# A change to a kernel

A Trainium2 kernel in Tile. Each change is traced through the code before it is run; then its result is given, and at the end why.

## The inputs

From the reference program:

~~~python
kernel_name = 'mk_macaron_d1_jaxref_r4_5a853a'
_drawn_inputs = setup_inputs
def setup_inputs(seed: int=0):
    np.random.seed(seed)
    _w = jnp.asarray
    def _L0_attn_setup():
        import jax, jax.numpy as jnp
        import numpy as np
        B, S, D, H = (2, 512, 256, 16)
        HD = D // H
        key = jax.random.key(seed)
        ks = jax.random.split(key, 5)
        return {'x': jax.random.normal(ks[0], (B, S, D), dtype=jnp.float32), 'qkv_w': jax.random.normal(ks[1], (3 * D, D), dtype=jnp.float32) * (1.0 / np.sqrt(D)), 'qkv_b': jax.random.normal(ks[2], (3 * D,), dtype=jnp.float32) * 0.02, 'proj_w': jax.random.normal(ks[3], (D, D), dtype=jnp.float32) * (1.0 / np.sqrt(D)), 'proj_b': jax.random.normal(ks[4], (D,), dtype=jnp.float32) * 0.02}
    _L0_attn_in = _L0_attn_setup()
    def _L0_ffn_setup():
        import jax, jax.numpy as jnp
        import numpy as np
        TOP_K = 4
        CAP_FACTOR = 4
        def swiglu(x, w1, w2, w3):
            return jax.nn.silu(x @ w1) * (x @ w3) @ w2
        key = jax.random.key(seed)
        ks = jax.random.split(key, 8)
        B, S, D, H, E = (2, 512, 256, 128, 32)
        Hs = 2 * H
        sd = lambda *sh: 1.0 / np.sqrt(sh[-2])
        x = jax.random.normal(ks[0], (B, S, D), dtype=jnp.float32)
        Wg = jax.random.normal(ks[1], (D, E), dtype=jnp.float32) * (1.0 / np.sqrt(D))
        W1 = jax.random.normal(ks[2], (E, D, H), dtype=jnp.float32) * (1.0 / np.sqrt(D))
        W3 = jax.random.normal(ks[3], (E, D, H), dtype=jnp.float32) * (1.0 / np.sqrt(D))
        W2 = jax.random.normal(ks[4], (E, H, D), dtype=jnp.float32) * (1.0 / np.sqrt(H))
        Ws1 = jax.random.normal(ks[5], (D, Hs), dtype=jnp.float32) * (1.0 / np.sqrt(D))
        Ws3 = jax.random.normal(ks[6], (D, Hs), dtype=jnp.float32) * (1.0 / np.sqrt(D))
        Ws2 = jax.random.normal(ks[7], (Hs, D), dtype=jnp.float32) * (1.0 / np.sqrt(Hs))
        return {'x': x, 'Wg': Wg, 'W1': W1, 'W2': W2, 'W3': W3, 'Ws1': Ws1, 'Ws2': Ws2, 'Ws3': Ws3}
    _L0_ffn_in = _L0_ffn_setup()
    _d = {'L0_attn_x': _L0_attn_in['x'], 'L0_attn_qkv_w': _L0_attn_in['qkv_w'], 'L0_attn_qkv_b': _L0_attn_in['qkv_b'], 'L0_attn_proj_w': _L0_attn_in['proj_w'], 'L0_attn_proj_b': _L0_attn_in['proj_b'], 'L0_ffn_Wg': _L0_ffn_in['Wg'], 'L0_ffn_W1': _L0_ffn_in['W1'], 'L0_ffn_W2': _L0_ffn_in['W2'], 'L0_ffn_W3': _L0_ffn_in['W3'], 'L0_ffn_Ws1': _L0_ffn_in['Ws1'], 'L0_ffn_Ws2': _L0_ffn_in['Ws2'], 'L0_ffn_Ws3': _L0_ffn_in['Ws3']}
    _x0 = _d['L0_attn_x']
    _d['L0_attn_x'] = jax.random.normal(jax.random.fold_in(jax.random.key(seed), 1), (1, 4096, 256), dtype=_x0.dtype)
    del _x0
    return _d
def setup_inputs(seed=0):
    import zlib
    import numpy as np
    out = dict(_drawn_inputs(seed))
    spreads = {}
    factors = {'L0_attn_proj_b': 3.162}
    for name, (base, spread) in spreads.items():
        noise = np.random.default_rng([zlib.crc32(name.encode()), seed]).standard_normal(out[name].shape)
        drawn = base * np.exp(spread * noise) if base else spread * noise
        out[name] = jnp.asarray(drawn.astype(out[name].dtype))
    for name, factor in factors.items():
        out[name] = (out[name] * factor).astype(out[name].dtype)
    return out
~~~

## The kernel

This version passes the check below. Parts that the changes do not touch are left out, as marked.

~~~python
from contextlib import ExitStack
import concourse.bass as bass
import concourse.tile as tile
from concourse import mybir
from concourse._compat import with_exitstack
from concourse.bass_isa import ReduceOp
from concourse.masks import make_identity, make_upper_triangular
F32 = mybir.dt.float32
I32 = mybir.dt.int32
U32 = mybir.dt.uint32
AF = mybir.ActivationFunctionType
ALU = mybir.AluOpType
AX = mybir.AxisListType
PSUM = bass.MemoryType.PSUM
DRAM = bass.MemoryType.DRAM
P = 128
T = 4096
D = 256
NT = T // P
NC = D // P
EPS = 1e-5
NH = 16
HD = 16
HP = 32
NG = NH * HP // P
HG = NH // NG
HV = HD + 1
QB = 512
QT = QB // P
NQB = T // QB
SCALE = 0.25
SAFE = 60.0
E = 32
K = 4
H = 128
HS = 256
CAP = 4 * T * K // E
S0 = 512
LOW = 256
BO = 128
NOV = 24
NOVMAX = 112
NSLOT = E * S0 + NOVMAX * BO
CLEARED = E * S0 + NOV * BO
LATER = (3, 4, 5, 6)
PIECES = 24
RW = D + 2 * K
KR = K + 1
BIG = float(1 << 20)
ORDERED = {getattr(mybir.EngineType, n) for n in ("PE", "Activation", "DVE", "SP")}
@with_exitstack
def kernel_body(
    ctx: ExitStack,
    tc: tile.TileContext,
    x: bass.AP,
    wqkv: bass.AP,
    bqk: bass.AP,
    bv: bass.AP,
    wproj: bass.AP,
    bproj: bass.AP,
    wg: bass.AP,
    wexp: bass.AP,
    ws13: bass.AP,
    ws2: bass.AP,
    out: bass.AP,
):
    nc = tc.nc
    const = ctx.enter_context(tc.tile_pool(name="const", bufs=1))
    dram = ctx.enter_context(tc.tile_pool(name="dram", bufs=1, space=DRAM))
    x_in = x.rearrange("b (t p) d -> p (b t) d", p=P)
    x_out = out.rearrange("b (t p) d -> p (b t) d", p=P)
    xgs = [dram.tile([NSLOT + P, RW], F32, name=f"xg{i}") for i in range(2)]
    ys = dram.tile([NSLOT + T * KR, D], F32, name="ys")
    by_token = ys[NSLOT:, :].rearrange("(t p k) d -> p t k d", p=P, k=KR)
    x1 = dram.tile([T, D], F32, name="x1")
    x1_at = x1[:].rearrange("(t p) d -> p t d", p=P)
    xTd = dram.tile([len(LATER), P, NC * QB], F32, name="xTd")
    qd = dram.tile([NQB, NG // 2, 2 * HG, HV, QB], F32, name="qd")
    ident = const.tile([P, P], F32, name="ident")
    make_identity(nc, ident[:])
    before = const.tile([P, P], F32, name="before")
    make_upper_triangular(nc, before[:], val=1.0, diag=False)
    ones = const.tile([P, P], F32, name="ones")
    nc.gpsimd.memset(ones[:], 1.0)
    def iota(name, shape, pattern, base, step):
        t = const.tile(shape, F32, name=name)
        nc.gpsimd.iota(
            t[:], pattern, base=base, channel_multiplier=step, allow_small_or_imprecise_dtypes=True
        )
        return t
# ... lines 91 to 95 left out
    first = const.tile([P, E], F32, name="first")
    nc.vector.tensor_scalar(first[:], iota_e[:], float(S0), None, ALU.mult)
    zeros = const.tile([P, RW], F32, name="zeros")
    nc.vector.memset(zeros[:], 0.0)
    wg_sb = const.tile([P, NC, E], F32, name="wg_sb")
    nc.scalar.dma_start(wg_sb[:], wg.rearrange("(c p) e -> p c e", p=P))
    ws13_sb = const.tile([P, NC, 2 * HS], F32, name="ws13_sb")
    nc.scalar.dma_start(ws13_sb[:], ws13.rearrange("(c p) h -> p c h", p=P))
    ws2_sb = const.tile([P, HS // P, D], F32, name="ws2_sb")
    nc.scalar.dma_start(ws2_sb[:], ws2.rearrange("(c p) d -> p c d", p=P))
    wproj_sb = const.tile([P, NG // 2, D], F32, name="wproj_sb")
# ... lines 107 to 113 left out
    bqk_sb = const.tile([P, 2 * NG], F32, name="bqk_sb")
    nc.scalar.dma_start(bqk_sb[:], bqk)
    def normalize(pool, xt, xn, n, on_act=False):
        mv = pool.tile([P, n, 2], F32, tag="mv", name="mv")
        for i in range(n):
            st = pool.tile([P, 6], F32, tag="st", name="st")
            nc.vector.bn_stats(st[:], xt[:, i, :])
            nc.vector.bn_aggr(mv[:, i, :], st[:])
        ve = pool.tile([P, n], F32, tag="ve", name="ve")
        nc.vector.tensor_scalar(ve[:], mv[:, :, 1], EPS, None, ALU.add)
        r = pool.tile([P, n], F32, tag="r", name="r")
        r2 = pool.tile([P, n], F32, tag="r2", name="r2")
        nc.vector.tensor_scalar(
            r2[:].bitcast(I32), ve[:].bitcast(I32), 1, None, ALU.arith_shift_right
        )
        nc.vector.tensor_scalar(
            r[:].bitcast(I32), r2[:].bitcast(I32), -1.0, float(0x5F3759DF), ALU.mult, ALU.add
        )
        for _ in range(3):
            nc.vector.scalar_tensor_tensor(r2[:], r[:], -0.5, r[:], ALU.mult, ALU.mult)
            nc.vector.tensor_mul(r2[:], r2[:], ve[:])
            nc.vector.scalar_tensor_tensor(r[:], r2[:], 1.5, r[:], ALU.add, ALU.mult)
        yield
        if on_act:
            nc.vector.scalar_tensor_tensor(r2[:], mv[:, :, 0], -1.0, r[:], ALU.mult, ALU.mult)
        for i in range(n):
            if on_act:
                nc.scalar.activation(
                    xn[i], xt[:, i, :], AF.Identity, bias=r2[:, i : i + 1], scale=r[:, i : i + 1]
                )
            else:
                nc.vector.tensor_scalar(
                    xn[i], xt[:, i, :], mv[:, i, 0:1], r[:, i : i + 1], ALU.subtract, ALU.mult
                )
    def turned(pm, xn, n, xT, copy):
        for c in range(NC):
            for i0 in range(0, n, QT):
                tp = pm.tile([P, QB], F32, tag="m", name="tp")
                for i in range(QT):
                    nc.tensor.transpose(
                        tp[:, i * P : (i + 1) * P], xn[i0 + i][:, c * P : (c + 1) * P], ident[:]
                    )
                copy(xT[:, c, i0 * P : (i0 + QT) * P], tp[:])
                yield
    class Layer:
        def __init__(self, index, keep, n, copy):
            self.index, self.n, self.copy = index, n, copy
            self.xg = xgs[index]
            self.nch = NT // n
            self.wk = keep.tile([P, NT, K], F32, name=f"wk{index}")
            self.sidx = keep.tile([P, NT, K], I32, name=f"sidx{index}")
            for name, m in (("count", E), ("held", E), ("total", 1), ("shift", E)):
                t = keep.tile([P, m], F32, name=f"{name}{index}")
                nc.vector.memset(t[:], 0.0)
                setattr(self, name, t)
            self.given = keep.tile([P, 3, self.nch, E], F32, name=f"given{index}")
        def route(self, ch, xt, pool, pm):
            n, t0 = self.n, ch * self.n
            count, held, total, shift = self.count, self.held, self.total, self.shift
            chunk = slice(t0, t0 + n)
            shape = [P, n, E]
            def tile(shape, name, dtype=F32, bufs=1):
                return pool.tile(shape, dtype, tag=name, name=name, bufs=bufs)
            def over_e(a):
                return a.unsqueeze(2).to_broadcast(shape)
            def over_t(a):
                return a.unsqueeze(1).to_broadcast(shape)
            xr = tile([P, n, RW], "xr", bufs=3 if self.index == 0 else 2)
            xT = tile([P, NC, n * P], "xT", bufs=self.nch if self.index == 0 else 1)
            self.xT = xT
            rows = [xr[:, i, 0:D] for i in range(n)]
            yield from normalize(pool, xt, rows, n, on_act=self.index == 0)
            yield
            yield from turned(pm, rows, n, xT, self.copy)
            lg = pm.tile([P, n, E], F32, tag="m", name="lg")
            for t in range(n):
# ... lines 190 to 201 left out
            nc.scalar.activation(sc[:], sc[:], AF.Exp)
            yield
            den = tile([P, n], "den_e")
            nc.vector.tensor_reduce(den[:], sc[:], AX.X, ALU.add)
            nc.vector.reciprocal(den[:], den[:])
            nc.vector.tensor_tensor(sc[:], sc[:], over_e(den[:]), ALU.mult)
            top = tile([P, n, 8], "top")
            idx = tile([P, n, 8], "idx", U32)
            for t in range(n):
                nc.vector.max(top[:, t, :], sc[:, t, :])
                nc.vector.max_index(idx[:, t, :], top[:, t, :], sc[:, t, :])
            nc.vector.tensor_scalar(
                xr[:, :, D + K :], iota_y[:, :n, :], float(t0 * P * KR), None, ALU.add
            )
            idxf = xr[:, :, D : D + K]
            nc.vector.tensor_copy(idxf, idx[:, :, 0:K])
            yield
            hot = [tile(shape, f"hot{k}") for k in range(K)]
            mask = tile(shape, "mask")
# ... lines 221 to 226 left out
            nc.vector.tensor_add(mask[:], mask[:], hot[3][:])
            yield
            pos_ps = pm.tile([P, 2, n, E], F32, tag="m", name="pos_ps")
            for i, lhs in ((0, ones), (1, before)):
# ... lines 231 to 243 left out
            nc.vector.tensor_add(pos[:], cum[:, 0:n, :], pos_ps[:, 1])
            yield
            need = tile([P, E], "need")
            nc.vector.tensor_scalar(need[:], count[:], float(BO - 1 - S0), 0.0, ALU.add, ALU.max)
            needi = tile([P, E], "needi", I32)
            nc.vector.tensor_copy(needi[:], need[:])
            nc.vector.tensor_scalar(
# ... lines 251 to 270 left out
            over = tile(shape, "over")
            nc.vector.tensor_scalar(over[:], pos[:], float(CAP), BIG, ALU.is_ge, ALU.mult)
            nc.vector.tensor_tensor(over[:], over[:], over_t(first[:]), ALU.add)
            step = tile(shape, "step")
            nc.vector.scalar_tensor_tensor(
                step[:], pos[:], float(S0), over_t(behind[:]), ALU.is_ge, ALU.mult
            )
            nc.vector.tensor_add(over[:], over[:], step[:])
            nc.vector.tensor_tensor(step[:], pos[:], over_t(full[:]), ALU.is_ge)
            nc.vector.tensor_tensor(step[:], step[:], over_t(anew[:]), ALU.mult)
            nc.vector.tensor_add(over[:], over[:], step[:])
            nc.vector.tensor_add(pos[:], pos[:], over[:])
            nc.vector.tensor_scalar(full[:], number, 0.0, None, ALU.is_gt)
            nc.vector.tensor_mul(full[:], full[:], anew[:])
            nc.vector.tensor_add(shift[:], shift[:], full[:])
            nc.vector.tensor_copy(held[:], need[:])
            yield
            slot = tile([P, n, K], "slot")
            for k in range(K):
                nc.vector.tensor_mul(hot[k][:], hot[k][:], pos[:])
                nc.vector.tensor_reduce(slot[:, :, k], hot[k][:], AX.X, ALU.add)
            beyond = tile([P, n, K], "beyond")
            nc.vector.tensor_scalar(beyond[:], slot[:], BIG, -BIG, ALU.is_ge, ALU.mult)
            nc.vector.tensor_add(self.sidx[:, chunk, :], slot[:], beyond[:])
            nc.vector.tensor_scalar(beyond[:], slot[:], BIG, 0.5, ALU.is_lt, ALU.mult)
            nc.vector.tensor_mul(self.wk[:, chunk, :], top[:, :, 0:K], beyond[:])
            group = f"scatter{self.index}"
            for t in range(n):
                for k in range(K):
                    ins = nc.gpsimd.indirect_dma_start(
                        out=self.xg[:],
                        out_offset=bass.IndirectOffsetOnAxis(
                            ap=self.sidx[:, t0 + t, k : k + 1], axis=0
                        ),
                        in_=xr[:, t, :],
                        in_offset=None,
                    ).ins
                    tc.declare_no_dep(ins, group=group, reason="rows of their own")
                    tc.add_to_no_dep_group(group, ins)
            yield
        def shared(self, ch, xt, xT, pool, pm):
            nh = HS // P
            for i0 in range(0, self.n, QT):
                hT = pool.tile([P, nh, QB], F32, tag="shT", name="shT")
                for hc in range(nh):
                    u = pool.tile([P, QB], F32, tag="u", name="u")
                    for j in range(2):
                        ps = pm.tile([P, QB], F32, tag="m", name="sh_ps")
                        h0 = j * HS + hc * P
                        for c in range(NC):
                            nc.tensor.matmul(
                                ps[:],
                                ws13_sb[:, c, h0 : h0 + P],
                                xT[:, c, i0 * P : (i0 + QT) * P],
                                start=(c == 0),
                                stop=(c == NC - 1),
                            )
                        if j == 0:
                            th = pool.tile([P, QB], F32, tag="th", name="th")
                            nc.scalar.activation(th[:], ps[:], AF.Tanh, scale=0.5)
                            nc.vector.scalar_tensor_tensor(
                                u[:], th[:], 1.0, ps[:], ALU.add, ALU.mult
                            )
                        else:
                            nc.vector.tensor_mul(hT[:, hc, :], u[:], ps[:])
                        yield
                for i in range(0, QT, 2):
                    o = pm.tile([P, 2, D], F32, tag="m", name="so")
                    for j in range(2):
                        for hc in range(nh):
                            nc.tensor.matmul(
                                o[:, j, :],
                                hT[:, hc, (i + j) * P : (i + j + 1) * P],
                                ws2_sb[:, hc, :],
                                start=(hc == 0),
                                stop=(hc == nh - 1),
                            )
                    t = i0 + i
                    nc.vector.scalar_tensor_tensor(
                        xt[:, t : t + 2, :], o[:], 0.25, xt[:, t : t + 2, :], ALU.mult, ALU.add
                    )
                    yield
            t0 = ch * self.n
            nc.sync.dma_start(by_token[:, t0 : t0 + self.n, K, :], xt[:])
        def shared_half(self, xt, xT, t0, pool, pm, bufs=3):
            nh = HS // P
            made = []
            for hc in range(nh):
                pair = []
                for j in range(2):
                    ps = pm.tile([P, QB], F32, tag="m", name="sh_ps")
# ... lines 362 to 371 left out
                th = pool.tile([P, QB], F32, tag="th", name="th", bufs=2 * bufs - 2)
                nc.scalar.activation(th[:], pair[0][:], AF.Tanh, scale=0.5)
                made.append((th, *pair))
            yield
            hT = pool.tile([P, nh, QB], F32, tag="shT", name="shT", bufs=bufs)
            for hc, (th, h1, h3) in enumerate(made):
                u = pool.tile([P, QB], F32, tag="u", name="u")
                nc.vector.scalar_tensor_tensor(u[:], th[:], 1.0, h1[:], ALU.add, ALU.mult)
                nc.vector.tensor_mul(hT[:, hc, :], u[:], h3[:])
            yield
            for i in range(0, QT, 2):
                o = pm.tile([P, 2, D], F32, tag="m", name="so")
# ... lines 384 to 393 left out
                nc.vector.scalar_tensor_tensor(part, o[:], 0.25, part, ALU.mult, ALU.add)
            nc.sync.dma_start(by_token[:, t0 : t0 + QT, K, :], xt)
            yield
        def low(self, pool):
            least = pool.tile([P, 1], F32, name="least", bufs=1)
            nc.vector.tensor_reduce(least[:], self.count[:], AX.X, ALU.min)
            flag = pool.tile([P, 1], I32, name="low", bufs=1)
            nc.vector.tensor_scalar(flag[:], least[:], float(LOW), None, ALU.is_lt)
            return flag
        def clear_low(self, pool):
            n = LOW // P
            shape = [P, E, n]
            at = pool.tile(shape, F32, name="at", bufs=1)
            nc.gpsimd.iota(
                at[:],
                [[0, E], [P, n]],
                base=0,
# ... lines 411 to 413 left out
            row = pool.tile(shape, F32, name="low_row", bufs=1)
# ... lines 415 to 421 left out
            count = self.count[:].unsqueeze(2).to_broadcast(shape)
            nc.vector.tensor_tensor(at[:], at[:], count, ALU.is_lt)
            nc.vector.tensor_scalar(at[:], at[:], float(NSLOT), None, ALU.mult)
            nc.vector.tensor_add(row[:], row[:], at[:])
            away = pool.tile([P, 1], F32, name="low_away", bufs=1)
            nc.vector.tensor_scalar(away[:], iota_p[:], float(NSLOT), None, ALU.add)
            rowi = pool.tile([P, E * n], I32, name="low_rowi", bufs=1)
# ... lines 429 to 431 left out
            for i in range(E * n):
                nc.gpsimd.indirect_dma_start(
                    out=self.xg[:],
                    out_offset=bass.IndirectOffsetOnAxis(ap=rowi[:, i : i + 1], axis=0),
                    in_=zeros[:],
                    in_offset=None,
                )
        def experts(self, low=None):
            if low is not None:
                few = nc.values_load(low[0:1, 0:1], min_val=0, max_val=1)
                with tc.If(few > 0), tc.tile_pool(name="low", bufs=1) as pool:
                    self.clear_low(pool)
            with (
                tc.tile_pool(name=f"expert{self.index}", bufs=3, reuse_waits="tile") as pool,
                tc.tile_pool(name=f"ps_t{self.index}", bufs=2, space=PSUM) as ps_t,
                tc.tile_pool(name=f"ps_h{self.index}", bufs=4, space=PSUM) as ps_h,
                tc.tile_pool(name=f"ps_o{self.index}", bufs=2, space=PSUM) as ps_o,
# ... lines 449 to 462 left out
        def share_out(self, pool, pm, scratch):
            def tile(n, name, dtype=F32, pool=pool):
                name = f"{name}_{self.index}"
                return pool.tile([P, n], dtype, tag=name, name=name, bufs=1)
            self.wrow = tile(NOVMAX, "wrow", I32)
            self.eb = tile(NOVMAX, "eb")
            self.more = tile(1, "more", I32)
            nc.vector.tensor_scalar(self.more[:], self.total[:], float(NOV), None, ALU.is_gt)
            whole = tile(1, "whole", I32, scratch)
            nc.vector.tensor_copy(whole[:], iota_p[:])
            nc.vector.tensor_scalar(
# ... lines 474 to 482 left out
            for h in range(self.nch // nch):
                columns = tile(3, f"columns{h}")
                for i in range(3):
                    tp = pm.tile([P, P], F32, tag="m", name="given_ps")
# ... lines 487 to 493 left out
                nc.vector.tensor_scalar(member[:], iota_b[:], columns[:, 0:1], None, ALU.is_ge)
                nc.vector.tensor_scalar(inside[:], iota_b[:], end[:], None, ALU.is_lt)
                nc.vector.tensor_mul(member[:], member[:], inside[:])
                halves.append((member, columns))
            ps = pm.tile([P, NOVMAX], F32, tag="m", name="eb_ps")
# ... lines 499 to 511 left out
        def clear_rest(self, pool, ps_t, halves):
            nch = P // E
            taken = pool.tile([P, nch, E], F32, tag="taken", name="taken", bufs=1)
# ... lines 515 to 521 left out
            tp = ps_t.tile([P, P], F32, tag="tp", name="taken_ps")
            nc.tensor.transpose(tp[:], taken[:].rearrange("p c e -> p (c e)"), ident[:])
            ps = ps_t.tile([P, NOVMAX], F32, tag="tp", name="limit_ps")
            for h, (member, columns) in enumerate(halves):
                limit = pool.tile([P, 1], F32, tag="limit", name="limit", bufs=1)
# ... lines 527 to 534 left out
            full = pool.tile([P, NOVMAX], F32, tag="full", name="full", bufs=1)
            nc.vector.tensor_scalar(full[:], iota_b[:], float(BO), iota_p[:], ALU.mult, ALU.add)
            row = pool.tile([P, NOVMAX], F32, tag="row", name="row", bufs=1)
            nc.vector.tensor_scalar(row[:], full[:], float(E * S0), None, ALU.add)
            nc.vector.tensor_tensor(full[:], full[:], ps[:], ALU.is_lt)
            nc.vector.tensor_scalar(full[:], full[:], float(NSLOT), None, ALU.mult)
            nc.vector.tensor_add(row[:], row[:], full[:])
            away = pool.tile([P, 1], F32, tag="away", name="away", bufs=1)
            nc.vector.tensor_scalar(away[:], iota_p[:], float(NSLOT), None, ALU.add)
            rowi = pool.tile([P, NOVMAX], I32, tag="rowi", name="rowi", bufs=1)
            nc.vector.tensor_scalar(rowi[:], row[:], away[:], None, ALU.min)
            for b in range(NOV, NOVMAX):
                nc.gpsimd.indirect_dma_start(
                    out=self.xg[:],
                    out_offset=bass.IndirectOffsetOnAxis(ap=rowi[:, b : b + 1], axis=0),
                    in_=zeros[:],
                    in_offset=None,
# ... lines 552 to 554 left out
            def weights(i):
                if i < len(blocks):
                    made.append(self.load_weights(*blocks[i], pool))
            def rows(i):
                if i < len(blocks):
                    made[i].update(self.load_rows(*blocks[i], pool))
# ... lines 561 to 574 left out
        def load_weights(self, kind, i, pool):
            tag = "w" if kind == "expert" else "wb"
            w = pool.tile([P, 2 * NC * H + D], F32, tag=tag, name=tag, bufs=4)
            if kind == "expert":
                nc.sync.dma_start(w[:], wexp[i * P : (i + 1) * P, :])
            else:
                nc.gpsimd.indirect_dma_start(
                    out=w[:],
                    out_offset=None,
                    in_=wexp,
                    in_offset=bass.IndirectOffsetOnAxis(ap=self.wrow[:, i : i + 1], axis=0),
                )
            return {"w": w}
        def load_rows(self, kind, i, pool):
            if kind == "expert":
                n, r, e = S0 // P, i * S0, float(i)
            else:
                n, r, e = 1, E * S0 + i * BO, self.eb[:, i : i + 1]
            tag = "xb" if n > 1 else "xbb"
            xb = pool.tile([P, n, RW], F32, tag=tag, name=tag)
            parts = n if kind == "expert" and i == 0 else 1
            rows = self.xg[r : r + n * P, :].rearrange("(p i) d -> p i d", p=P)
            for a in range(0, n, n // parts):
# ... lines 598 to 600 left out
        def turn(self, b, pool, ps_t):
            n, xb = b["n"], b["xb"]
            xT = pool.tile([P, NC, S0], F32, tag="xT", name="xT", bufs=2)
            for c in range(NC):
                tp = ps_t.tile([P, S0], F32, tag="tp", name="xbt_ps")
# ... lines 606 to 609 left out
                if c % 2:
                    nc.vector.tensor_copy(xT[:, c, : n * P], tp[:, : n * P])
                else:
                    nc.scalar.copy(xT[:, c, : n * P], tp[:, : n * P])
            pair = pool.tile([P, S0 // P, K], F32, tag="pair", name="pair")
# ... lines 615 to 617 left out
            to = pool.tile([P, S0 // P], F32, tag="to", name="to")
            nc.vector.tensor_reduce(to[:, :n], pair[:, :n], AX.X, ALU.add)
            toi = pool.tile([P, S0 // P], I32, tag="toi", name="toi", bufs=12)
            slot = iota_s[:] if n > 1 else iota_p[:]
            nc.vector.scalar_tensor_tensor(
                toi[:, :n], slot, float(b["r"]), to[:, :n], ALU.add, ALU.max
            )
            b["xT"], b["toi"] = xT, toi
        def first_half(self, b, pool, ps_h):
            w, xT, n = b["w"], b["xT"], b["n"]
            h = []
            for j in range(2):
                ps = ps_h.tile([P, S0], F32, tag="h", name="h")
# ... lines 631 to 639 left out
            s1 = pool.tile([P, S0], F32, tag="s1", name="s1", bufs=2)
            nc.scalar.activation(s1[:, : n * P], h[0][:, : n * P], AF.Silu)
            hT = pool.tile([P, S0], F32, tag="hT", name="hT", bufs=2)
            nc.vector.tensor_mul(hT[:, : n * P], s1[:, : n * P], h[1][:, : n * P])
            b["hT"] = hT
        def second_half(self, b, pool, ps_o):
            w2, hT, n = b["w"][:, 2 * NC * H :], b["hT"], b["n"]
            yb = pool.tile([P, S0 // P, D], F32, tag="yb", name="yb", bufs=6)
            group = f"send{self.index}"
            for i0 in range(0, n, 2):
                m = min(2, n - i0)
                o = ps_o.tile([P, 2, D], F32, tag="o", name="o")
# ... lines 652 to 655 left out
                if i0 % 4:
                    nc.scalar.copy(yb[:, i0 : i0 + m, :], o[:, :m, :])
                else:
                    nc.vector.tensor_copy(yb[:, i0 : i0 + m, :], o[:, :m, :])
            for i in range(n):
                ins = nc.gpsimd.indirect_dma_start(
                    out=ys[:],
                    out_offset=bass.IndirectOffsetOnAxis(ap=b["toi"][:, i : i + 1], axis=0),
                    in_=yb[:, i, :],
                    in_offset=None,
# ... lines 666 to 668 left out
        def finished(self, pool, t, xt):
            y = pool.tile([P, KR, D], F32, tag="y", name="y")
            nc.sync.dma_start(y[:], by_token[:, t, :, :])
            self.add_up(y, t, xt)
        def add_up(self, y, t, xt):
            for k in range(K):
                nc.vector.scalar_tensor_tensor(
                    xt,
                    y[:, k, :],
                    self.wk[:, t, k : k + 1],
                    y[:, K, :] if k == 0 else xt,
                    ALU.mult,
                    ALU.add,
                )
    def first_front(layer, keep):
        n = layer.n
        with (
            tc.tile_pool(name="front", bufs=2) as pool,
            tc.tile_pool(name="ps_f", bufs=8, space=PSUM) as pm,
            tc.manual_schedule(engines=ORDERED),
        ):
            rows = 8
            zero = pool.tile([P, rows * RW], F32, name="zero", bufs=1)
            nc.vector.memset(zero[:], 0.0)
            nch = layer.nch
            xts = [
                pool.tile([P, n, D], F32, tag="x", name="xt", bufs=nch) for _ in range(nch)
            ]
            def load(ch, m):
                for i in range(0, n, m):
                    t = ch * n + i
                    nc.sync.dma_start(xts[ch][:, i : i + m, :], x_in[:, t : t + m, :])
# ... lines 701 to 716 left out
            )
            routes = [layer.route(ch, xts[ch], pool, pm) for ch in range(nch)]
            xTs = []
            def go_on(ch, pieces):
                for _ in range(pieces):
                    next(routes[ch])
            turns = NC * n // QT
            def norm(ch):
                go_on(ch, 2)
                xTs.append(layer.xT)
            def halves():
                for h in range(NT // QT):
                    ch, i = divmod(h, n // QT)
                    yield layer.shared_half(
                        xts[ch][:, i * QT : (i + 1) * QT, :],
                        xTs[ch][:, :, i * QB : (i + 1) * QB],
                        h * QT,
                        pool,
                        pm,
                    )
            half = halves()
            late = []
            def finish():
                while late:
                    next(late.pop(0))
            norm(0)
            go_on(0, turns)
            norm(1)
            for ch in range(nch):
# ... lines 746 to 749 left out
                go_on(ch, 2)
                one, two = (next(half), next(half)) if ch > 0 else (iter(()), iter(()))
                next(one, None)
                go_on(ch, 3)
                next(one, None)
                next(two, None)
                if ch + 2 < nch:
                    norm(ch + 2)
                next(one, None)
                next(two, None)
                if ch > 0:
                    late.append(two)
            flag = layer.low(keep)
            layer.share_out(keep, pm, pool)
            for it in half:
                next(it)
                next(it)
                finish()
                late.append(it)
            finish()
        return flag
    def projections(layer, side):
        keep, kT, v = side
        norm = keep.tile([P, 2, NQB], F32, name="norm")
        sums = keep.tile([P, NC, NQB], F32, name="sums")
        with (
            tc.tile_pool(name="proj", bufs=2, reuse_waits="tile") as pool,
            tc.tile_pool(name="ps_p", bufs=8, space=PSUM) as pm,
            tc.manual_schedule(engines=ORDERED),
        ):
            wqk_sb = pool.tile([P, NC, 2, NG // 2, P], F32, name="wqk_sb", bufs=1)
# ... lines 781 to 791 left out
            bias_sb = pool.tile([P, 2, NG // 2], F32, name="bias_sb", bufs=1)
            swapped = pool.tile([P, 2 * NG], F32, name="swapped", bufs=1)
# ... lines 794 to 799 left out
            high_half = pool.tile([P, 1], F32, name="high_half", bufs=1)
# ... lines 801 to 805 left out
            one_row = pool.tile([P, 1], F32, name="one_row", bufs=1)
            nc.vector.tensor_scalar(one_row[:], behind[:], SCALE, None, ALU.mult)
            wv_sb = pool.tile([P, NC, NH, HD], F32, name="wv_sb", bufs=1)
# ... lines 809 to 815 left out
            bv_sb = pool.tile([1, NH, HD], F32, name="bv_sb", bufs=1)
            nc.scalar.dma_start(bv_sb[:], bv.rearrange("o (h r) -> o h r", r=HP)[:, :, :HD])
            bproj_sb = pool.tile([P, D], F32, name="bproj_sb", bufs=1)
            nc.scalar.dma_start(bproj_sb[:], bproj.to_broadcast([P, D]))
            nc.vector.memset(v[:, :, :, HD : HD + 1], 1.0)
            def fetch(t):
                y = pool.tile([P, KR, D], F32, tag="y", name="y", bufs=6)
                nc.sync.dma_start(y[:], by_token[:, t, :, :])
                return y
            ys_of = {}
            def begin(c):
                xt = pool.tile([P, QT, D], F32, tag="x", name="xt")
# ... lines 828 to 831 left out
                xn = pool.tile([P, QT, D], F32, tag="xn", name="xn")
                rows = [xn[:, i, :] for i in range(QT)]
                for _ in normalize(pool, xt, rows, QT):
                    pass
                nc.gpsimd.tensor_tensor(
                    xt[:], xt[:], bproj_sb[:].unsqueeze(1).to_broadcast([P, QT, D]), ALU.add
# ... lines 838 to 840 left out
            def queries_or_keys(c, i, xT):
# ... lines 842 to 850 left out
                part = pool.tile([P, NG // 2, QB], F32, tag="q", name="q", bufs=3)
                for h in range(NG // 2):
                    ps = pm.tile([P, QB], F32, tag="m", name="qk_ps")
# ... lines 854 to 865 left out
                    sq = pool.tile([P, QB], F32, tag="sq", name="sq", bufs=NG)
# ... lines 867 to 876 left out
            def norms(c, i, squares):
                ps = pm.tile([P, QB], F32, tag="m", name="sq_ps")
                for h in range(NG // 2):
                    nc.tensor.matmul(
                        ps[h * 2 * HP : (h + 1) * 2 * HP, :],
                        of_half,
                        squares[h][:],
                        start=True,
                        stop=True,
                    )
                nc.vector.tensor_reduce(norm[:, i, c : c + 1], ps[:], AX.X, ALU.max)
            def values(c, xT):
                for t in range(0, QT, 2):
                    ps = pm.tile([P, 2, D], F32, tag="m", name="v_ps")
                    for a in range(2):
# ... lines 892 to 898 left out
                        for cc in range(NC):
# ... lines 900 to 905 left out
                            )
                    t0 = c * QT + t
                    nc.scalar.copy(
                        v[:, t0 : t0 + 2, :, 0:HD],
                        ps[:].rearrange("p a (h r) -> p a h r", r=HD),
                    )
# ... lines 912 to 914 left out
            for c in range(NQB):
                xT = pool.tile([P, NC, QB], F32, tag="xT", name="xT")
                sums_of = iter([sums[:, cc, c : c + 1] for cc in range(NC)])
                for _ in turned(
# ... lines 919 to 922 left out
                    lambda out, ps: nc.scalar.activation(
                        out, ps, AF.Identity, accum_out=next(sums_of)
                    ),
                ):
                    pass
                q2 = queries_or_keys(c, 0, xT)
                if c + 1 < NQB:
# ... lines 930 to 935 left out
            most = small.tile([P, 3], F32, name="most")
            nc.vector.tensor_reduce(most[:, 0:2], norm[:], AX.X, ALU.max)
            mean_in = small.tile([P, NC], F32, name="mean_in")
            nc.vector.tensor_reduce(mean_in[:], sums[:], AX.X, ALU.add)
            nc.vector.tensor_scalar(mean_in[:], mean_in[:], 1.0 / T, None, ALU.mult)
            ps = pm.tile([P, NG // 2], F32, tag="m", name="kmean_ps")
# ... lines 942 to 950 left out
            mean = small.tile([P, NG // 2], F32, name="mean")
            nc.vector.tensor_add(mean[:], ps[:], bias_sb[:, 1, :])
            nc.vector.tensor_mul(mean[:], mean[:], mean[:])
            ps = pm.tile([P, 1], F32, tag="m", name="mean_ps")
# ... lines 955 to 963 left out
            bound = small.tile([P, 2], F32, name="bound")
# ... lines 965 to 968 left out
            top = small.tile([P, 2], F32, name="top")
            nc.gpsimd.partition_all_reduce(top[:], bound[:], P, ReduceOp.max)
            shift = small.tile([P, 1], F32, name="shift")
            nc.vector.tensor_scalar(shift[:], top[:, 0:1], -1.0, SAFE, ALU.mult, ALU.add)
            nc.vector.tensor_scalar(shift[:], shift[:], 0.0, -4 * SAFE, ALU.min, ALU.max)
            low = small.tile([P, 1], F32, name="low")
            nc.vector.tensor_sub(low[:], shift[:], top[:, 1:2])
            within = small.tile([P, 1], F32, name="within")
            nc.vector.tensor_scalar(within[:], low[:], -SAFE, None, ALU.is_ge)
            flag = small.tile([P, 1], I32, name="flag")
# ... lines 979 to 982 left out
    def read_queries(q, b, g):
        for j in range(HG):
            nc.sync.dma_start(q[j * HP : j * HP + HV, :], qd[b, g // 2, 2 * j + g % 2])
    def take_maxima(kT):
        with (
            tc.tile_pool(name="maxima", bufs=2, reuse_waits="tile") as pool,
            tc.tile_pool(name="ps_x", bufs=3, space=PSUM) as ps_x,
        ):
            for b in range(NQB):
                for g in range(NG):
                    q = pool.tile([P, QB], F32, tag="q", name="q")
                    nc.vector.memset(q[:], 0.0)
                    read_queries(q, b, g)
                    most = pool.tile([P, QB], F32, tag="most", name="most")
                    for t in range(QT):
                        neg = pool.tile([P, P], F32, tag="neg", name="neg")
                        nc.gpsimd.memset(neg[:], 0.0)
                        for j in range(HG):
                            rows = slice(j * HP, (j + 1) * HP)
                            part = pool.tile([P, NQB // 2], F32, tag="part", name="part")
                            for i in range(NQB // 2):
                                ps = ps_x.tile([P, 2, QB], F32, tag="s", name="max_ps")
# ... lines 1005 to 1020 left out
                        tp = ps_x.tile([P, P], F32, tag="m", name="neg_ps", bufs=1)
# ... lines 1022 to 1029 left out
    class Banks:
        RING = 6
        def __init__(self, pool):
            self.all = pool.tile([P, self.RING + 2, QB], F32, name="banks")
            self.next = 0
            self.turn = 0
            self.over = False
            self.lent = 0
        def acc(self):
            return self.all[:, self.RING + self.turn, :]
        def other(self):
            return self.RING + 1 - self.turn
        def tile(self, shape, dtype, tag, name):
            self.lent = 1
            if self.over:
                self.next = (self.next + 1) % (self.RING + 2)
            bank = self.all[:, self.next if self.over else self.other(), :]
            n = 1
            for m in shape[1:]:
                n *= m
            names = "abcd"[: len(shape) - 1]
            sizes = dict(zip(names, shape[1:]))
            return bank[:, :n].rearrange(f"p ({' '.join(names)}) -> p {' '.join(names)}", **sizes)
        def scores(self):
            n = HG
            banks, runs = [], []
            if not self.lent:
                banks.append(self.other())
                runs.append([0])
                n -= 1
            self.lent = max(0, self.lent - 1)
            ring = [(self.next + i) % self.RING for i in range(n)]
            self.next = (self.next + n) % self.RING
            for i, k in enumerate(ring):
                banks.append(k)
                if i >= 2 and len(runs[-1]) == 1 and k == ring[i - 1] + 1:
                    runs[-1].append(len(banks) - 1)
                else:
                    runs.append([len(banks) - 1])
            return banks, runs
    def attention(layer, kT, v, shift, keep):
# ... lines 1071 to 1073 left out
        with (
            tc.tile_pool(name="attend", bufs=2, reuse_waits="tile") as pool,
            tc.tile_pool(name="ps_a", bufs=1, space=PSUM) as ps_a,
            tc.manual_schedule(engines=ORDERED),
        ):
            pm = Banks(ps_a)
            nc.vector.memset(pm.all[:, Banks.RING :, :], 0.0)
            q_tiles = [pool.tile([P, QB], F32, name=f"q{i}", bufs=1) for i in range(3)]
            for q in q_tiles:
                nc.vector.memset(q[:], 0.0)
            def load_queries(b, g):
                q = q_tiles[(b * NG + g) % 3]
                read_queries(q, b, g)
                qs[b, g] = q
            def shift_queries(b, g):
                q = qs[b, g]
                nc.vector.tensor_scalar(q[:], q[:], shift[:], None, ALU.add)
            def load_x(b):
                xs[b] = pool.tile([P, QT, D], F32, tag="x", name="xq")
                nc.sync.dma_start(xs[b][:], x1_at[:, b * QT : (b + 1) * QT, :])
            def scores(b, g, t):
                banks, runs = pm.scores()
                q = qs[b, g]
                for j in range(HG):
                    rows = slice(j * HP, (j + 1) * HP)
                    nc.tensor.matmul(
                        pm.all[:, banks[j], :],
                        kT[rows, g, t * P : (t + 1) * P],
                        q[rows, :],
                        start=True,
                        stop=True,
                    )
                ex = pool.tile([P, HG, QB], F32, tag="ex", name="ex", bufs=3)
                for run in runs:
                    i, k, n = run[0], banks[run[0]], len(run)
                    nc.scalar.activation(
                        ex[:, i : i + n, :], pm.all[:, k : k + n, :], AF.Exp, scale=SCALE
                    )
                return ex
# ... lines 1113 to 1128 left out
            def divide(n, b, g, acc):
                o = pool.tile([P, QB], F32, tag="o", name="o")
                nc.vector.tensor_copy(o[:], acc)
                den = pool.tile([P, QB], F32, tag="den", name="den", bufs=1)
                nc.vector.stream_shuffle(den[:], o[:], [HD] * HP)
                nc.vector.reciprocal(den[:], den[:])
                if g % 2 == 0:
                    both = pool.tile([P, QB], F32, tag="both", name="both", bufs=3)
# ... lines 1137 to 1139 left out
                    )
                else:
                    both = outs[b, g // 2]
                    nc.vector.scalar_tensor_tensor(
# ... lines 1144 to 1146 left out
                    nc.vector.tensor_add(both[:], both[:], den[:])
                if g == NG - 1 and b < NQB - 1:
                    for i in range(0, QT, 2):
                        at(n + 5 + i, lambda i=i: project_out(b, i))
                    free = [
                        m
                        for m in range(n + 9, n + 1 + NG * NT)
                        if 3 <= (m - n - 1) % NT <= 24 and (m - n - 1) % 3 == 0
                    ]
                    for m, f in zip(free, front(b)):
                        at(m, f)
            def at(n, f):
                later.setdefault(n, []).append(f)
            def front(b):
                made = {}
                def piece():
                    if "it" not in made:
                        made["it"] = both()
                    next(made["it"], None)
                def both():
                    xt = xs[b]
                    yield from layer.route(b, xt, pool, pm)
                    if b not in LATER:
                        yield from layer.shared(b, xt, layer.xT, pool, pm)
                    elif b < NQB - 2:
                        nc.sync.dma_start(x1_at[:, b * QT : (b + 1) * QT, :], xt[:])
                        nc.sync.dma_start(
                            xTd[b - LATER[0]], layer.xT[:].rearrange("p c q -> p (c q)")
                        )
                return [piece] * PIECES
            def project_out(b, i):
                pr = pm.tile([P, 2, D], F32, tag="m", name="pr_ps")
# ... lines 1179 to 1185 left out
                            stop=(h == NG // 2 - 1),
                        )
                part = xs[b][:, i : i + 2, :]
                nc.vector.tensor_add(part, part, pr[:])
            load_queries(0, 0)
            shift_queries(0, 0)
            load_x(0)
            for i in range(CLEARED // P):
                at(
                    i + 1,
                    lambda i=i: nc.sync.dma_start(
                        xgs[1][i * P : (i + 1) * P, :], zeros[:]
                    ),
                )
            at(0, lambda: nc.vector.memset(zeros[:], 0.0))
            for n, (b, g, t) in enumerate(steps):
                if t == 0 and n + NT < len(steps):
                    nb, ng, _ = steps[n + NT]
                    at(n + 2, lambda nb=nb, ng=ng: load_queries(nb, ng))
                    at(n + 11, lambda nb=nb, ng=ng: shift_queries(nb, ng))
                    if ng == 0:
                        at(n + 2, lambda nb=nb: load_x(nb))
            ahead = 2
            parts = {n: scores(*steps[n]) for n in range(ahead)}
            for n, step in enumerate(steps):
                if n + ahead < len(steps):
                    parts[n + ahead] = scores(*steps[n + ahead])
                values(n, *step, parts.pop(n))
            for n in sorted(later):
                for f in later[n]:
                    f()
            pm.over = True
            last = NQB - 1
            layer.copy = nc.scalar.copy
            halves = {}
            def half(b, xt, xT):
                halves[b] = layer.shared_half(xt, xT, b * QT, pool, pm, bufs=2)
            half(last - 1, xs[last - 1][:], layer.xT)
            for b in LATER[:-1]:
                both = pool.tile([P, HG, QB], F32, tag="ex", name="ex", bufs=3)
                n = NC * QB
# ... lines 1227 to 1229 left out
                nc.sync.dma_start(x_of, x1_at[:, b * QT : (b + 1) * QT, :])
                half(b, x_of, flat[:, :n].rearrange("p (c q) -> p c q", c=NC))
            def go_on(b, pieces=1):
                for _ in range(pieces):
                    next(halves[b])
            go_on(last - 1, 2)
            for i in range(0, QT, 2):
                project_out(last, i)
            route = layer.route(last, xs[last], pool, pm)
            next(route)
            next(route)
            go_on(last - 1)
            go_on(LATER[0])
            for _ in range(NC + 1):
                next(route)
            go_on(LATER[0])
            go_on(LATER[1])
            for _ in range(3):
                next(route)
            go_on(LATER[0])
            for _ in range(2):
                next(route)
            half(last, xs[last][:], layer.xT)
            rest = [*LATER[1:-1], last]
            go_on(rest[0])
            layer.share_out(keep, pm, pool)
            for b, after in zip(rest, rest[1:]):
                go_on(after, 2)
                go_on(b)
            go_on(rest[-1])
    of_head = const.tile([P, HG, HP // HG], F32, name="of_head")
    nc.gpsimd.memset(of_head[:], 1.0)
    for base, step, sign in ((0, -HP, 1), (HD - 1, HP, -1)):
        nc.gpsimd.affine_select(
            of_head[:],
            of_head[:],
            pattern=[[step, HG], [0, HP // HG]],
            compare_op=ALU.is_ge,
            fill=0.0,
            base=base,
            channel_multiplier=sign,
        )
    of_both = const.tile([P, 2, HG, HP // HG], F32, name="of_both")
# ... lines 1273 to 1284 left out
    rows = const.tile([P, HG], F32, name="rows")
# ... lines 1286 to 1295 left out
    behind = const.tile([P, 1], F32, name="behind")
    nc.vector.tensor_reduce(behind[:], rows[:], AX.X, ALU.add)
    low_half = const.tile([P, 1], F32, name="low_half")
    nc.vector.tensor_reduce(low_half[:], of_head[:, :, 0], AX.X, ALU.add)
    with tc.tile_pool(name="keep0", bufs=1) as keep:
# ... lines 1301 to 1303 left out
        side = ctx.enter_context(tc.tile_pool(name="side", bufs=1, side="right"))
        with tc.tile_pool(name="kv", bufs=1, side="right", reuse_waits="tile") as kv:
            kT = kv.tile([P, NG, T], F32, name="kT")
            v = kv.tile([P, NT, NH, HV], F32, name="v")
# ... lines 1308 to 1314 left out
    with (
        tc.tile_pool(name="last", bufs=6, reuse_waits="tile") as pool,
        tc.manual_schedule(engines=ORDERED),
    ):
        ready = []
        for t in range(NT):
            xt = pool.tile([P, D], F32, tag="x", name="xt")
# ... lines 1322 to 1327 left out
_OUTS = [((1, T, D), "float32")]
def _laid_out(np, i):
# ... lines 1330 to 1336 left out
    def by_partition(a):
        return a.reshape(E, NC, P, H).transpose(0, 2, 1, 3).reshape(E, P, NC * H)
    return {
# ... lines 1340 to 1346 left out
        "wexp": np.concatenate(
            [by_partition(i["L0_ffn_W1"]), by_partition(i["L0_ffn_W3"]), i["L0_ffn_W2"]], axis=2
        ).reshape(E * P, 2 * NC * H + D),
        "ws13": np.concatenate([i["L0_ffn_Ws1"], i["L0_ffn_Ws3"]], axis=1),
        "ws2": i["L0_ffn_Ws2"],
    }
def kernel(**inputs):
# ... lines 1354 to 1361 left out
    for name, a in laid_out.items():
        a = _np.ascontiguousarray(a)
        arrays[f"in_{name}_dram"] = a
        args.append(
            nc.dram_tensor(
                f"in_{name}_dram", a.shape, _mybir.dt.from_np(a.dtype), kind="ExternalInput"
            ).ap()
        )
    for i, (shape, dtype) in enumerate(_OUTS):
        dt = _mybir.dt.from_np(_np.dtype(dtype))
        args.append(nc.dram_tensor(f"out_{i}_dram", shape, dt, kind="ExternalOutput").ap())
# ... lines 1373 to 1378 left out
~~~

## The check

Each version is built for the chip and then run in the instruction-level simulator with its race detector on. The run must end, and the outputs must be finite and agree with the reference within bounds. A version can fail by a data race, a semaphore race, a deadlock, NaN or inf, wrong values, a read of memory that it has not written, or a refusal by the build. The simulator fills memory that was never written with NaN and refuses most reads of bytes that still belong to an earlier tile. Tile gives a tile its slot at its first write; tiles of one tag take their slots in the order in which the code first writes them, while other ready work may be reordered; a deadlock over slots is found when the kernel is built.

## Change 1, to the kernel above

~~~diff
--- before.py
+++ after.py
@@ -43,7 +43,7 @@
 NSLOT = E * S0 + NOVMAX * BO
 CLEARED = E * S0 + NOV * BO
 LATER = (3, 4, 5, 6)
-PIECES = 24
+PIECES = 28
 RW = D + 2 * K
 KR = K + 1
 BIG = float(1 << 20)
@@ -291,22 +291,33 @@
                 nc.vector.tensor_reduce(slot[:, :, k], hot[k][:], AX.X, ALU.add)
             beyond = tile([P, n, K], "beyond")
             nc.vector.tensor_scalar(beyond[:], slot[:], BIG, -BIG, ALU.is_ge, ALU.mult)
-            nc.vector.tensor_add(self.sidx[:, chunk, :], slot[:], beyond[:])
-            nc.vector.tensor_scalar(beyond[:], slot[:], BIG, 0.5, ALU.is_lt, ALU.mult)
-            nc.vector.tensor_mul(self.wk[:, chunk, :], top[:, :, 0:K], beyond[:])
+            kept = tile([P, n, K], "kept")
+            nc.vector.tensor_scalar(kept[:], slot[:], BIG, 0.5, ALU.is_lt, ALU.mult)
+            nc.vector.tensor_mul(self.wk[:, chunk, :], top[:, :, 0:K], kept[:])
+            if self.index == 0:
+                nc.vector.tensor_add(self.sidx[:, chunk, :], slot[:], beyond[:])
+            else:
+                nc.vector.tensor_add(slot[:], slot[:], beyond[:])
             group = f"scatter{self.index}"
             for t in range(n):
+                rows = self.sidx[:, t0 + t, :]
+                if self.index > 0:
+                    at = pool.tile([P, K], I32, tag="at", name="at", bufs=2 * QT)
+                    nc.vector.tensor_copy(at[:], slot[:, t, :])
+                    rows = at[:]
                 for k in range(K):
                     ins = nc.gpsimd.indirect_dma_start(
                         out=self.xg[:],
                         out_offset=bass.IndirectOffsetOnAxis(
-                            ap=self.sidx[:, t0 + t, k : k + 1], axis=0
+                            ap=rows[:, k : k + 1], axis=0
                         ),
                         in_=xr[:, t, :],
                         in_offset=None,
                     ).ins
                     tc.declare_no_dep(ins, group=group, reason="rows of their own")
                     tc.add_to_no_dep_group(group, ins)
+                if self.index > 0:
+                    yield
             yield
         def shared(self, ch, xt, xT, pool, pm):
             nh = HS // P
@@ -1203,7 +1214,7 @@
                     nb, ng, _ = steps[n + NT]
                     at(n + 2, lambda nb=nb, ng=ng: load_queries(nb, ng))
                     at(n + 11, lambda nb=nb, ng=ng: shift_queries(nb, ng))
-                    if ng == 0:
+                    if ng == 1 and nb > 0:
                         at(n + 2, lambda nb=nb: load_x(nb))
             ahead = 2
             parts = {n: scores(*steps[n]) for n in range(ahead)}
@@ -1247,8 +1258,8 @@
             for _ in range(3):
                 next(route)
             go_on(LATER[0])
-            for _ in range(2):
-                next(route)
+            for _ in route:
+                pass
             half(last, xs[last][:], layer.xT)
             rest = [*LATER[1:-1], last]
             go_on(rest[0])
~~~

### Trace

1. The diff, hunk by hunk.
   - `PIECES` goes from 24 to 28: the list length returned by `front(b)`.
   - `route`: the 0.5 mask moves from `beyond` to a new tile `kept` [P, n, 4]. Layer 0 still writes `sidx`. Layer 1 adds `beyond` into `slot` in place, then copies each t into a new [P, 4] I32 tile, tag `at`, 8 buffers, which supplies the scatter offsets. Layer 1 yields after each t.
   - `attention`: `load_x(nb)` fires under `ng == 1 and nb > 0` instead of `ng == 0` (tag `x`, 2 buffers).
   - Tail: two `next(route)` become a full drain of `route`.

2. Constants. NG = 16*32/128 = 4, NT = 32, NQB = 8, QT = 4. One block b is 4*32 = 128 steps, 1024 in all. Layer 1 calls `normalize(pool, xt, rows, n, ...)` on `xs[b]`, which holds QT tiles, so n = 4.

3. Are there enough pieces? The printed yields of the old `route` are: one in `normalize`, one after it, two in `turned` (NC*4/4), then after Exp, idxf, mask, pos and held, and the last. That is 10. The old tail does 2 + 3 + 3 + 2 = 10 calls, which agrees with no yield in the left-out lines. The new layer-1 count is 14. `shared` adds 4 + 2 = 6 yields, and one more resume issues the `by_token` DMA: 21 resumes for b = 0..2. LATER blocks 3..5 need 15, the resume that sends `x1_at` and `xTd`. Block 6 needs 13 to pass the last scatter. All are below 28.

4. Does `free` offer 28 places? Put k = m - n - 1, from 8 to 127, a multiple of 3, with k%32 in 3..24. The first 32 give 9..24: 6. The second gives 36..54: 7. The third gives 69..87: 7. The fourth gives 99..120: 8. The total is 28, so `zip` truncates nothing. The 21st piece falls at k = 99. The left-out lines that call `divide` fix n exactly; the `% NT` window reads as n being the last step of b.

5. Does moving `load_x` break the two `x` slots? Formerly it fired at start of (b-1, g=3) + 2, about k = 98 in the block in which `front(b-2)` runs. The new last piece at k = 99 would have followed that. Now n + NT is (nb, 1, 0), so n is (nb, 0, 0) and the load is at block start + 2. First trip: n = 0 gives nb = 0, ng = 1, excluded by `nb > 0`; the printed `load_x(0)` serves it. n = 128 loads 1 at step 130. Middle: 4 is loaded at 514, into the slot of `xs[2]`, whose last piece is at about 384 + 99 = 483. Last: 7 is loaded at 898 into the slot of `xs[5]`, whose 15th piece is at about 768 + 72. Every last accessor precedes the new first write in code order, so the release can arrive and no slot cycle forms.

6. Is `xs[b]` ready before its readers? `project_out(b, i)` is set at n + 5 and n + 7 after block b, over 100 steps after the load at block start. `front(b)` begins with k = 9. In the tail `xs[6]` and `xs[7]` hold the two slots, and both were loaded. The load reads x1 rows of block b, while the front's writes to `x1_at[b]` come after `xs[b]` was filled. No read precedes its producer.

7. `route` arithmetic. `beyond` is -BIG or 0; `kept` is 0.5 or 0 from the unmodified `slot`; then `slot + beyond` is formed. The old code wrote that same sum straight into I32 `sidx`. Now it is an FP32 tile followed by a `tensor_copy` to I32. The values are whole numbers below 2^24, which the Trainium skill's vector page gives as the limit of exactness, so the offsets are equal. In-place addition has same-shape operands element by element, and all operands are SBUF tiles on VectorE.

8. Does `slot` survive the yields? It has one buffer in tag `slot`. The last copy reads it in the 13th resume; the next block's `route` writes it at its own tenth resume, a block later. Other pieces between use other tags. `xr` has two buffers and is read by the scatters of all four t before the block after next reuses it. Tile records these reads.

9. Can an `at` slot be overwritten while a scatter still reads its offsets? Four tiles are made per block, eight slots, so block b+2 reuses b's. The four DMAs using an `at` tile are accessors of it. Offset tiles in a rotating tag already exist: `toi`, `bufs=12`, read by the scatter in `second_half`. Tile therefore must order the offset read, and the DVE copy waits for the DMA completions of two blocks before, which depend on nothing later. Closed.

10. Name checks. `at` in `route` is a local; the `at(n, f)` of `attention` is a separate closure. `rows` is rebound only after `normalize` and `turned` have ended. For layer 0, `rows` is `sidx[:, t0+t, :]`, sliced to the same [P, 1]. `sidx1` now has neither a write nor a read in the printed lines; `finished` and `add_up` use `wk`. A left-out reader would matter, but none shows.

11. Does the scatter overlap the clearing of `xgs[1]`? Clears run at steps 1..152 (19456/128 = 152). The first scatter of block 0 is still its tenth piece, k = 45, about step 173, later in code. The no-dependency group covers only scatters, whose rows are distinct; it does not name the clears.

12. PSUM. The new yields hold no `pm` tile. The pieces of `shared` shift later, but each `ps` and `o` is written and consumed in one piece, so a toggle of `turn` between pieces cannot separate them. Positions stay within 3..24 of a group, where they were before.

13. Tail. `for _ in route: pass` runs held, slot, four scatters and the end; a `for` takes StopIteration cleanly. No `go_on` depended on the removed stopping place, and `half(last, ...)` reads `layer.xT` afterwards as before. `share_out` reads totals finished earlier.

14. Space growth in `attend` is eight small `at` tiles and one 64-byte `kept`: some hundreds of bytes. The total cannot be formed from the printed lines.

15. Weighing. The riskiest new access is the `x` slot shared with a longer `front`; it closes on `if ng == 1 and nb > 0`, which places the load after the previous owner's 21st piece. The rotating `at` offsets close on their eight slots and recorded reads. The remaining doubt is the unused `sidx1` tile and unprinted lines. The forecast is a pass.

Verdict before the run: it passes the check (chance of passing: 88 in 100).

### Result

The version passed the check.

## Why change 1 passed

A near version deadlocked:

~~~text
DeadlockException: Deadlock detected!
Tile xq_22679 (needed by I-22680, InstDMACopy from kernel.py::1104) is waiting for a slot of tag 'x' of pool 'attend' (bufs=2); all of that tag's slots are held by xq_19426, xq_20788.
If the tiles on a line above must be live at the same time, raise bufs= for their tag or give some of them another tag.
  line 1384, in kernel: with _tile.TileContext(nc) as tc:
~~~

From that version to this one:

~~~diff
--- before.py
+++ after.py
@@ -1215,5 +1215,5 @@
                     at(n + 2, lambda nb=nb, ng=ng: load_queries(nb, ng))
                     at(n + 11, lambda nb=nb, ng=ng: shift_queries(nb, ng))
-                    if ng == 0:
+                    if ng == 1 and nb > 0:
                         at(n + 2, lambda nb=nb: load_x(nb))
             ahead = 2
~~~

The fragile place is tag `x`, two slots, in `attention`. Rule, from the statement of Tile under "The check" and the message: a tile takes its slot at first write, and the slot it waits for must be released by work that can still run.

The four new yields in `route` raise its layer-1 count from 10 to 14. For blocks 0 to 2, `shared` adds six, so the resume that issues `nc.sync.dma_start(by_token[...], xt[:])` moves from the 17th to the 21st. If the left-out `divide` call passes a block's last step, the `free` offsets put the 17th at 78 and the 21st at 99.

The near version keeps `if ng == 0:`, which loads block nb at offset 98 of block nb-1, one step before that last read of `xs[nb-2]`. Both DMAs are on `nc.sync`, and `ORDERED` includes SP. The load waits for a slot whose release needs a DMA queued behind it. The message names the load `xq_22679` and holders `xq_19426`, `xq_20788`; likely blocks 2, 0 and 1.

`if ng == 1 and nb > 0:` moves the load to offset 2 of its own block, after the 21st piece; `load_x(0)` still serves block 0. Before the change, offset 78 preceding 98 protected the old condition.

The trace in hindsight. The forecast was right. Step 5 decided it: "The new last piece at k = 99 would have followed that" is exactly the near version's deadlock. Recounted: 14 yields, 21 resumes, 28 places as 6 + 7 + 7 + 8, loads at 130, 514 and 898, clears through step 152 against a first scatter near 173. Step 4 rested on the left-out call of `divide` and said so; the near version's deadlock fits its reading. Steps 10 and 14 left a hidden reader of `sidx1` and the space total open; the pass settles both for this build and run. Chip behaviour: not run.

To carry over. When added yields push a generator's pieces later, recount where its last access to a rotating tile falls against the next load into that slot, especially when both are DMAs on one ordered queue.
